# Tail of the expert FFN: work split over Pool, early gate projection for the last item, and half-by-half evacuation of the last down projection

A Trainium2 kernel in raw Bass, reviewed for correctness before it was run.

## The reference

~~~python
import numpy as np
import jax
import jax.numpy as jnp
def _softmax(x, axis=-1):
    return jax.nn.softmax(x, axis=axis)
def _gelu(x):
    return jax.nn.gelu(x, approximate=True)
def _silu(x):
    return jax.nn.silu(x)
def _sigmoid(x):
    return jax.nn.sigmoid(x)
def _layernorm(x, axis=-1, eps=1e-05):
    m = jnp.mean(x, axis=axis, keepdims=True)
    v = jnp.var(x, axis=axis, keepdims=True)
    return (x - m) / jnp.sqrt(v + eps)
def _scatter_add(tgt, idx, src, axis=0):
    return tgt.at[idx].add(src)
def _segment_sum(src, seg, n):
    return jax.ops.segment_sum(src, seg, n)
kernel_name = 'mk_xattn_ffn_d1_seqx_r8_02c0a2'
def setup_inputs(seed: int=0):
    np.random.seed(seed)
    _w = jnp.asarray
    def _rec_inputs():
        import jax
        import jax.numpy as jnp
        _rk = jax.random.key(seed)
        x = -0.0002928 + 1 * jax.random.normal(jax.random.fold_in(_rk, 1), (4, 256, 128), jnp.float32)
        _lenS = 256 - jax.random.randint(jax.random.fold_in(_rk, 7), (4,), 0, max(1, 256 // 4) + 1, jnp.int32)
        _lenS2 = 64 - jax.random.randint(jax.random.fold_in(_rk, 8), (4,), 0, max(1, 64 // 4) + 1, jnp.int32)
        _ctx_512P = jax.random.normal(jax.random.fold_in(_rk, 11), (4, 16, 64), jnp.float32)
        _ctx_512c = jax.random.dirichlet(jax.random.fold_in(_rk, 511), 0.3 * jnp.ones((16,), jnp.float32), (4, 64))
        _ctx_512t = jnp.einsum('bsk,bkd->bsd', _ctx_512c, _ctx_512P)
        _ctx_512t = _ctx_512t * jax.lax.rsqrt(jnp.mean(jnp.square(_ctx_512t)) + 1e-12) * 0.953939
        ctx_512 = 0.00222621 + 0.99962 * (_ctx_512t + 0.3 * jax.random.normal(jax.random.fold_in(_rk, 611), (4, 64, 64), jnp.float32))
        return (x, ctx_512)
    x, ctx_512 = _rec_inputs()
    def _L0_xattn_setup():
        import jax, jax.numpy as jnp
        import numpy as np
        B, T, TC, C, CC, H = (2, 256, 64, 128, 64, 16)
        D = C // H
        def _heads(t):
            b, l, _ = t.shape
            return t.reshape(b, l, H, D).transpose(0, 2, 1, 3)
        key = jax.random.key(seed)
        ks = jax.random.split(key, 18)
        w = lambda k, i, o: jax.random.normal(k, (i, o), jnp.float32) / np.sqrt(i).astype(np.float32)
        return {'x': jax.random.normal(ks[0], (B, T, C), jnp.float32), 'cross_input': jax.random.normal(ks[1], (B, TC, CC), jnp.float32), 'Wk': w(ks[2], C, C), 'bk': jnp.zeros((C,), jnp.float32), 'Wq': w(ks[3], C, C), 'bq': jnp.zeros((C,), jnp.float32), 'Wv': w(ks[4], C, C), 'bv': jnp.zeros((C,), jnp.float32), 'Wck': w(ks[5], CC, C), 'bck': jnp.zeros((C,), jnp.float32), 'Wcq': w(ks[6], C, C), 'bcq': jnp.zeros((C,), jnp.float32), 'Wcv': w(ks[7], CC, C), 'bcv': jnp.zeros((C,), jnp.float32), 'Wp': w(ks[8], C, C), 'bp': jnp.zeros((C,), jnp.float32)}
    _L0_xattn_all = _L0_xattn_setup()
    _L0_xattn_in = {k: v for k, v in _L0_xattn_all.items() if k in ('Wk', 'bk', 'Wq', 'bq', 'Wv', 'bv', 'Wck', 'bck', 'Wcq', 'bcq', 'Wcv', 'bcv', 'Wp', 'bp')}
    del _L0_xattn_all
    def _L0_ffn_setup():
        import jax, jax.numpy as jnp
        import numpy as np
        H, I, E, K = (128, 64, 32, 8)
        B, S = (4, 128)
        def silu(x):
            return x * jax.nn.sigmoid(x)
        key = jax.random.key(seed)
        ks = jax.random.split(key, 14)
        def w(k, shape, fan_in):
            return jax.random.normal(k, shape, jnp.float32) / np.float32(np.sqrt(fan_in))
        return {'hidden_states': jax.random.normal(ks[0], (B, S, H), jnp.float32), 'Wr': w(ks[1], (H, E), H), 'br': jnp.zeros((E,), jnp.float32), 'Wg_s': w(ks[2], (H, I), H), 'bg_s': jnp.zeros((I,), jnp.float32), 'Wu_s': w(ks[3], (H, I), H), 'bu_s': jnp.zeros((I,), jnp.float32), 'Wd_s': w(ks[4], (I, H), I), 'bd_s': jnp.zeros((H,), jnp.float32), 'Wg': w(ks[5], (E, H, I), H), 'bg': jnp.zeros((E, I), jnp.float32), 'Wu': w(ks[6], (E, H, I), H), 'bu': jnp.zeros((E, I), jnp.float32), 'Wd': w(ks[7], (E, I, H), I), 'bd': jnp.zeros((E, H), jnp.float32)}
    _L0_ffn_all = _L0_ffn_setup()
    _L0_ffn_in = {k: v for k, v in _L0_ffn_all.items() if k in ('Wr', 'br', 'Wg_s', 'bg_s', 'Wu_s', 'bu_s', 'Wd_s', 'bd_s', 'Wg', 'bg', 'Wu', 'bu', 'Wd', 'bd')}
    del _L0_ffn_all
    return {'x': x, 'ctx_512': ctx_512, 'L0_xattn_Wk': _L0_xattn_in['Wk'], 'L0_xattn_bk': _L0_xattn_in['bk'], 'L0_xattn_Wq': _L0_xattn_in['Wq'], 'L0_xattn_bq': _L0_xattn_in['bq'], 'L0_xattn_Wv': _L0_xattn_in['Wv'], 'L0_xattn_bv': _L0_xattn_in['bv'], 'L0_xattn_Wck': _L0_xattn_in['Wck'], 'L0_xattn_bck': _L0_xattn_in['bck'], 'L0_xattn_Wcq': _L0_xattn_in['Wcq'], 'L0_xattn_bcq': _L0_xattn_in['bcq'], 'L0_xattn_Wcv': _L0_xattn_in['Wcv'], 'L0_xattn_bcv': _L0_xattn_in['bcv'], 'L0_xattn_Wp': _L0_xattn_in['Wp'], 'L0_xattn_bp': _L0_xattn_in['bp'], 'L0_ffn_Wr': _L0_ffn_in['Wr'], 'L0_ffn_br': _L0_ffn_in['br'], 'L0_ffn_Wg_s': _L0_ffn_in['Wg_s'], 'L0_ffn_bg_s': _L0_ffn_in['bg_s'], 'L0_ffn_Wu_s': _L0_ffn_in['Wu_s'], 'L0_ffn_bu_s': _L0_ffn_in['bu_s'], 'L0_ffn_Wd_s': _L0_ffn_in['Wd_s'], 'L0_ffn_bd_s': _L0_ffn_in['bd_s'], 'L0_ffn_Wg': _L0_ffn_in['Wg'], 'L0_ffn_bg': _L0_ffn_in['bg'], 'L0_ffn_Wu': _L0_ffn_in['Wu'], 'L0_ffn_bu': _L0_ffn_in['bu'], 'L0_ffn_Wd': _L0_ffn_in['Wd'], 'L0_ffn_bd': _L0_ffn_in['bd']}
def reference(x, ctx_512, L0_xattn_Wk, L0_xattn_bk, L0_xattn_Wq, L0_xattn_bq, L0_xattn_Wv, L0_xattn_bv, L0_xattn_Wck, L0_xattn_bck, L0_xattn_Wcq, L0_xattn_bcq, L0_xattn_Wcv, L0_xattn_bcv, L0_xattn_Wp, L0_xattn_bp, L0_ffn_Wr, L0_ffn_br, L0_ffn_Wg_s, L0_ffn_bg_s, L0_ffn_Wu_s, L0_ffn_bu_s, L0_ffn_Wd_s, L0_ffn_bd_s, L0_ffn_Wg, L0_ffn_bg, L0_ffn_Wu, L0_ffn_bu, L0_ffn_Wd, L0_ffn_bd):
    import jax
    import jax.numpy as jnp
    def _L0_xattn_ref(x, cross_input, Wk, bk, Wq, bq, Wv, bv, Wck, bck, Wcq, bcq, Wcv, bcv, Wp, bp):
        import jax, jax.numpy as jnp
        import numpy as np
        B, T, TC, C, CC, H = (2, 256, 64, 128, 64, 16)
        D = C // H
        def _heads(t):
            b, l, _ = t.shape
            return t.reshape(b, l, H, D).transpose(0, 2, 1, 3)
        scale = np.float32(1.0 / np.sqrt(D))
        q = _heads(x @ Wq + bq)
        k = _heads(x @ Wk + bk)
        v = _heads(x @ Wv + bv)
        att = jnp.einsum('bhqd,bhkd->bhqk', q, k) * scale
        causal = jnp.tril(jnp.ones((T, T), bool))
        att = jnp.where(causal[None, None], att, -jnp.inf)
        y = jnp.einsum('bhqk,bhkd->bhqd', jax.nn.softmax(att, axis=-1), v)
        qc = _heads(x @ Wcq + bcq)
        kc = _heads(cross_input @ Wck + bck)
        vc = _heads(cross_input @ Wcv + bcv)
        attc = jnp.einsum('bhqd,bhkd->bhqk', qc, kc) * scale
        y = y + jnp.einsum('bhqk,bhkd->bhqd', jax.nn.softmax(attc, axis=-1), vc)
        y = y.transpose(0, 2, 1, 3).reshape(x.shape[0], T, C)
        return y @ Wp + bp
    def _L0_ffn_ref(hidden_states, Wr, br, Wg_s, bg_s, Wu_s, bu_s, Wd_s, bd_s, Wg, bg, Wu, bu, Wd, bd):
        import jax, jax.numpy as jnp
        import numpy as np
        H, I, E, K = (128, 64, 32, 8)
        B, S = (4, 128)
        def silu(x):
            return x * jax.nn.sigmoid(x)
        b, s, h = hidden_states.shape
        T = b * s
        x = hidden_states.reshape(T, h)
        logits = jnp.dot(x.astype(jnp.float32), Wr) + br
        aff = jax.nn.sigmoid(logits)
        top_v, top_i = jax.lax.top_k(aff, K)
        top_w = top_v / (jnp.sum(top_v, axis=-1, keepdims=True) + 1e-09)
        top_w = top_w.astype(hidden_states.dtype)
        e_total = Wr.shape[1]
        w_full = jnp.zeros((T, e_total), hidden_states.dtype)
        w_full = w_full.at[jnp.arange(T)[:, None], top_i].set(top_w)
        shared = jnp.dot(silu(jnp.dot(x, Wg_s) + bg_s) * (jnp.dot(x, Wu_s) + bu_s), Wd_s) + bd_s
        gate = silu(jnp.einsum('th,ehi->eti', x, Wg) + bg[:, None, :])
        up = jnp.einsum('th,ehi->eti', x, Wu) + bu[:, None, :]
        down = jnp.einsum('eti,eih->eth', gate * up, Wd) + bd[:, None, :]
        routed = jnp.einsum('te,eth->th', w_full, down)
        return (shared + routed).reshape(b, s, h)
    x = x + _L0_xattn_ref(_layernorm(x, axis=-1), ctx_512, L0_xattn_Wk, L0_xattn_bk, L0_xattn_Wq, L0_xattn_bq, L0_xattn_Wv, L0_xattn_bv, L0_xattn_Wck, L0_xattn_bck, L0_xattn_Wcq, L0_xattn_bcq, L0_xattn_Wcv, L0_xattn_bcv, L0_xattn_Wp, L0_xattn_bp)
    x = x + _L0_ffn_ref(_layernorm(x, axis=-1), L0_ffn_Wr, L0_ffn_br, L0_ffn_Wg_s, L0_ffn_bg_s, L0_ffn_Wu_s, L0_ffn_bu_s, L0_ffn_Wd_s, L0_ffn_bd_s, L0_ffn_Wg, L0_ffn_bg, L0_ffn_Wu, L0_ffn_bu, L0_ffn_Wd, L0_ffn_bd)
    return x
_drawn_inputs = setup_inputs
def setup_inputs(seed=0):
    import zlib
    import numpy as np
    out = dict(_drawn_inputs(seed))
    spreads = {'L0_xattn_bk': (0.0, 0.8),
     'L0_xattn_bq': (0.0, 0.282),
     'L0_xattn_bv': (0.0, 0.1),
     'L0_xattn_bck': (0.0, 0.8),
     'L0_xattn_bcq': (0.0, 0.1),
     'L0_xattn_bcv': (0.0, 0.1),
     'L0_xattn_bp': (0.0, 0.1),
     'L0_ffn_br': (0.0, 0.1),
     'L0_ffn_bg_s': (0.0, 0.1),
     'L0_ffn_bu_s': (0.0, 0.1),
     'L0_ffn_bd_s': (0.0, 0.1),
     'L0_ffn_bg': (0.0, 0.495),
     'L0_ffn_bu': (0.0, 0.511),
     'L0_ffn_bd': (0.0, 0.304)}
    factors = {}
    for name, (base, spread) in spreads.items():
        noise = np.random.default_rng([zlib.crc32(name.encode()), seed]).standard_normal(out[name].shape)
        drawn = base * np.exp(spread * noise) if base else spread * noise
        out[name] = jnp.asarray(drawn.astype(out[name].dtype))
    for name, factor in factors.items():
        out[name] = (out[name] * factor).astype(out[name].dtype)
    return out
~~~

## The kernel before

This version passed the check below.

Parts that the change does not touch are left out, as marked.

~~~python
from contextlib import ExitStack
import concourse.bass as bass
from concourse import mybir
F32 = mybir.dt.float32
F32R = mybir.dt.float32r
BF16 = mybir.dt.bfloat16
ACT = mybir.ActivationFunctionType
ALU = mybir.AluOpType
AX = mybir.AxisListType
P = 128
BATCH, SEQ, C = 4, 256, 128
CTX, CTX_C = 64, 64
HEADS, D = 16, 8
GROUP = 4
GROUPS = HEADS // GROUP
STEPS = BATCH * GROUPS
TOKENS = BATCH * SEQ
CTX_KEYS = BATCH * CTX
TILES = TOKENS // P
CHUNK = 512
CHUNKS = TOKENS // CHUNK
PARTS = 3
QUERY_PARTS, KEY_PARTS = (0, 1, 0), (0, 0, 1)
NORM_GROUPS = ((0, 2), (2, 4), (4, 8))
SHIFT_ROW = PARTS * GROUP * D
ROWS = SHIFT_ROW + GROUP
PART = GROUP * D
RING = 4
EXPERTS, TOP, INNER = 32, 8, 64
SPREADS = 4
SPREAD_UNITS = 4
PAIRS = EXPERTS // 2
UNITS = PAIRS + 1
SHARED = PAIRS
SCALE = float(1.0 / D ** 0.5)
LN_EPS = 1e-5
MASKED = -1e30
BIAS_GATE, BIAS_UP = 0, UNITS
BIAS_Q, BIAS_K, BIAS_CQ, BIAS_CK = range(2 * UNITS, 2 * UNITS + 4)
BIAS_ROWS = 2 * UNITS + 4
ORDER = ((1, BIAS_K), (0, BIAS_Q), (2, BIAS_CQ))
LEAD = 6
LAST = 4
WORK = ([(u, c) for c in range(CHUNKS) for u in range(LEAD)]
        + [(u, c) for u in range(LEAD, UNITS - LAST) for c in range(CHUNKS)]
        + [(u, c) for c in range(CHUNKS) for u in range(UNITS - LAST, UNITS)])
ITEMS = len(WORK)
assert WORK[-1][0] == SHARED
SLOTS = 6
ROUND_STEP = STEPS - SLOTS
LAST_USE = {u: max(n for n, e in enumerate(WORK) if e[0] == u) for u in range(UNITS)}
FIRST_USE = {u: min(n for n, e in enumerate(WORK) if e[0] == u) for u in range(UNITS)}
SPLIT_AT = {LAST_USE[u - SLOTS] + 4: u for u in range(SLOTS, UNITS)}
CHUNK_DONE = [max(n for n, e in enumerate(WORK) if e[1] == c) for c in range(CHUNKS)]
assert all(n < FIRST_USE[u] for n, u in SPLIT_AT.items()) and len(SPLIT_AT) == UNITS - SLOTS
B_NAT0, B_NATC, B_NAT1, B_ST, B_OUT, B_MISC = 0, 1, 2, 4, 6, 7
B_GATE, B_UP, B_WIDE = 0, 2, 4
B_QKC, B_VALUE, B_CV, B_CK = 4, 7, 2, 3
def build(nc, x, ctx, w, out):
    with ExitStack() as stack:
        def sb(name, shape, dt=F32, until=None):
            return (until or stack).enter_context(nc.sbuf_tensor(name, shape, dt))
        def sem(name):
            return stack.enter_context(nc.semaphore(name))
        psum = stack.enter_context(nc.psum_tensor("psum", [P, 8, CHUNK], F32))
# ... lines 66 to 97 left out
        xT_hi = sb("xT_hi", [P, TOKENS], F32R)
        xT_lo = sb("xT_lo", [P, TOKENS], F32R)
        ctxT = sb("ctxT", [CTX_C, BATCH, 2, CTX])
        value = sb("value", [P, TILES, HEADS, D + 1])
        cvalue = sb("cvalue", [P, BATCH, HEADS // 2, 32 + D + 1])
        row_max = sb("row_max", [P, 2, 4, GROUP], F32R)
        probs = sb("probs", [P, 2, 4, CHUNK])
        o_sb = sb("o_sb", [P, 2, CHUNK])
        r_den = sb("r_den", [P, 16])
        o_norm = sb("o_norm", [P, 2, 4 * PART])
# ... lines 108 to 120 left out
        with ExitStack() as attention:
# ... lines 122 to 129 left out
            spread_f = sb("spread_f", [P, SPREAD_UNITS, P], until=attention)
        gate = sb("gate", [P, 3, CHUNK])
        gated = sb("gated", [P, 3, CHUNK])
        hid = sb("hid", [P, 3, CHUNK])
        hid_hi = sb("hid_hi", [P, 3, CHUNK], F32R)
        hid_lo = sb("hid_lo", [P, 3, CHUNK], F32R)
        ffnT = sb("ffnT", [P, CHUNK])
        result = sb("result", [P, TILES, C])
        in_x = [sem(f"in_x{k}") for k in range(len(NORM_GROUPS))]
# ... lines 139 to 150 left out
        in_down_bias = sem("in_down_bias")
        in_ffn = [sem(f"in_ffn{k}") for k in range(SLOTS)]
        placed_k = [[sem(f"placed_k{k}_{g}") for g in range(GROUPS)] for k in range(2)]
        placed_q = [[sem(f"placed_q{k}_{g}") for g in range(GROUPS)] for k in range(2)]
# ... lines 155 to 167 left out
        y_added = sem("y_added")
        ffn_lo = sem("ffn_lo")
        pool_lo_done = sem("pool_lo_done")
        v_chain = sem("v_chain")
# ... lines 172 to 193 left out
        x2_normed = sem("x2_normed")
        x2T_split = sem("x2T_split")
        w_r_split = sem("w_r_split")
        b_down_split = sem("b_down_split")
        logits_ready = sem("logits_ready")
        route_ready = sem("route_ready")
        gated_done = sem("gated_done")
        hid_done = sem("hid_done")
        hid_lo_done = sem("hid_lo_done")
        last_hid = sem("last_hid")
        last_lo = sem("last_lo")
        result_ready = sem("result_ready")
        have_ctxT2 = sem("have_ctxT2")
        w_qkv_rounded = sem("w_qkv_rounded")
        ck_rounded = sem("ck_rounded")
        xT_rounded = sem("xT_rounded")
        qkc_rounded = sem("qkc_rounded")
        w_r_rounded = sem("w_r_rounded")
        b_down_rounded = sem("b_down_rounded")
        spread_copied = sem("spread_copied")
        ffn_rounded = sem("ffn_rounded")
        shift_placed = sem("shift_placed")
        exp_done = sem("exp_done")
        o_copied = sem("o_copied")
        yT_rounded = sem("yT_rounded")
        x2T_rounded = sem("x2T_rounded")
        exp_neg_ready = sem("exp_neg_ready")
        routeT_ready = sem("routeT_ready")
        gate_done = sem("gate_done")
        hid_rounded = sem("hid_rounded")
        last_hi = sem("last_hi")
        ffnT_copied = sem("ffnT_copied")
        t_bias = sem("t_bias")
        t_ffn_bias = sem("t_ffn_bias")
        t_ctx = sem("t_ctx")
        m_ck = sem("m_ck")
        m_cv = sem("m_cv")
        t_x = sem("t_x")
        m_qkc = sem("m_qkc")
        m_v = sem("m_v")
        m_nat = sem("m_nat")
        t_max = sem("t_max")
        m_st = sem("m_st")
        m_out = sem("m_out")
        t_out = sem("t_out")
        t_y = sem("t_y")
        m_proj = sem("m_proj")
        t_x2 = sem("t_x2")
        m_router = sem("m_router")
        t_route = sem("t_route")
        m_gate = sem("m_gate")
        m_up = sem("m_up")
        m_wide = sem("m_wide")
        m_down = sem("m_down")
        t_ffn = sem("t_ffn")
        x_t = x.rearrange("a s c -> (a s) c").rearrange("(t p) c -> p t c", p=P)
        out_t = out.rearrange("a s c -> (a s) c").rearrange("(t p) c -> p t c", p=P)
        def row(v):
            return v.rearrange("(o n) -> o n", o=1)
        def bank(n, cols=CHUNK):
            return psum[:, n, 0:cols]
        def tokens(b, tile=None):
            lo = b * SEQ + (tile or 0) * P
            return slice(lo, lo + (SEQ if tile is None else P))
        TAIL = ("y_turn", "project", "x2_turn", "router")
        tail_at = {2: [("ffn_bias", 0)]}
        late_at = {}
        between_at = {}
        for b in range(BATCH - 1):
            for n, name in enumerate(TAIL):
                tail_at.setdefault(4 * b + 6 + n, []).append((name, b))
            between_at[4 * b + 8] = [("norm", b)]
            late_at[4 * b + 11] = [("route_turn", b)]
        beside = {(0, "A"): ("attend", STEPS - 1),
                  (0, "B"): ("turn_out", STEPS - 2),
                  (1, "A"): ("x2_turn", BATCH - 2),
                  (1, "B"): ("router", BATCH - 2),
                  (1, "C"): ("turn_out", STEPS - 1),
                  (2, "A"): ("y_turn", BATCH - 1),
                  (2, "B"): ("project", BATCH - 1),
                  (3, "A"): ("route_turn", BATCH - 2),
                  (4, "A"): ("x2_turn", BATCH - 1),
                  (4, "B"): ("router", BATCH - 1),
                  (6, "A"): ("route_turn", BATCH - 1)}
        v_beside = {(0, "B"): ("norm", BATCH - 2),
                    (1, "C"): ("router", BATCH - 2),
                    (2, "A"): ("weights", BATCH - 2),
                    (2, "C"): ("project", BATCH - 1),
                    (3, "B"): ("norm", BATCH - 1),
                    (4, "C"): ("router", BATCH - 1),
                    (5, "A"): ("weights", BATCH - 1)}
        assert max(beside) <= (LEAD, "A")
        LAST_ITEM = ITEMS - 1
        POOL_LO = [*range(8)]
        VECTOR_LO = [n for n in range(LAST_ITEM) if n not in POOL_LO]
        def projected(b, n, half):
            if n == 0:
                return keys[:, half, tokens(b)]
            return queries[:, half, b, n - 1, :]
        def lo_done(n):
            if n in POOL_LO:
                return pool_lo_done, POOL_LO.index(n) + 1
            return hid_lo_done, VECTOR_LO.index(n) + 1
        def routed(n):
            return sum(u != SHARED for u, _ in WORK[:n])
        def rows_of(n):
            return slice(INNER if WORK[n][0] == SHARED else 0, P)
        HALF = CHUNK // 2
        HALVES = (slice(0, HALF), slice(HALF, CHUNK))
        block = stack.enter_context(nc.Block())
        def rows_of_part(part):
            return slice(part, SHIFT_ROW, PARTS)
        def place_keys(eng, b, g):
            mine = slice(PART * g, PART * (g + 1))
            for part, half in enumerate(KEY_PARTS):
                eng.dma_start(key_rows[rows_of_part(part), b % 2, g, :].bitcast(F32),
                              keys[mine, half, tokens(b)].bitcast(F32)).then_inc(placed_k[b % 2][g], 16)
        def place_queries(eng, b, g):
            mine = slice(PART * g, PART * (g + 1))
            for part, half in enumerate(QUERY_PARTS):
                eng.dma_start(query_rows[rows_of_part(part), b % 2, g, :, :].bitcast(F32),
                              queries[mine, half, b, :, :].bitcast(F32)).then_inc(placed_q[b % 2][g], 16)
        def place_ctx_keys(eng, g):
            for part, half in enumerate(KEY_PARTS):
                eng.dma_start(ckey_rows[rows_of_part(part), g, :].bitcast(F32),
                              ckeys[PART * g:PART * (g + 1), half, :].bitcast(F32)).then_inc(placed_ck[g], 16)
# ... lines 320 to 343 left out
        def load_unit(sp, u):
            slot = u % SLOTS
            if u >= SLOTS:
                sp.wait_ge(ffn_lo, u - SLOTS + 1)
            if u == SHARED:
                sp.dma_start(w_ffn[:, slot, 0, 0:INNER], w["Wg_s"]).then_inc(in_ffn[slot], 16)
                sp.dma_start(w_ffn[:, slot, 0, INNER:P], w["Wu_s"]).then_inc(in_ffn[slot], 16)
                sp.dma_start(w_ffn[INNER:P, slot, 2, :], w["Wd_s"]).then_inc(in_ffn[slot], 16)
                return
            for n, name in enumerate(("Wg", "Wu")):
                sp.dma_start(w_ffn[:, slot, n, :].rearrange("h (e i) -> h e i", e=2),
                             w[name][2 * u:2 * u + 2].rearrange("e h i -> h e i")).then_inc(in_ffn[slot], 16)
# ... lines 356 to 358 left out
        def _(sp):
# ... lines 360 to 371 left out
            sp.dma_start(w_ctx[:, 1, :], w["Wcv"]).then_inc(in_w_cv, 16)
            for n, name in enumerate(("bv", "bcv")):
                sp.dma_start(b_wide[:, n, :], row(w[name]).to_broadcast([P, C])).then_inc(in_wide, 16)
            place_batch(sp, 0)
# ... lines 376 to 389 left out
            sp.dma_start(b_down[2 * EXPERTS:2 * EXPERTS + 1, :], row(w["bd_s"])).then_inc(in_down_bias, 16)
            for u in range(SLOTS):
                load_unit(sp, u)
            place_batch(sp, 2)
            place_batch(sp, 3)
            for u in range(SLOTS, UNITS):
                load_unit(sp, u)
            for n, (first, end) in enumerate(((0, 4), (4, 6), (6, 8))):
                sp.wait_ge(result_ready, n + 1)
                sp.dma_start(out_t[:, first:end, :], result[:, first:end, :]).then_inc(stored, 16)
            sp.wait_ge(stored, 16 * 3)
        @block.gpsimd
        def _(pool):
# ... lines 403 to 459 left out
            def split_unit(u):
                k = u % SLOTS
                pool.wait_ge(ffn_rounded, u + 1)
                ins = pool.tensor_tensor(w_ffn_lo[:, k, :, :], w_ffn[:, k, :, :], w_ffn_hi[:, k, :, :].bitcast(F32),
                                         ALU.subtract).then_inc(ffn_lo, 1)
            def add_y(i):
                b, g = divmod(i, GROUPS)
# ... lines 467 to 478 left out
            for i in range(STEPS):
# ... lines 480 to 484 left out
                for_k1 = probs[:, i % 2, 2, :].rearrange("p (j q) -> p j q", j=GROUP)
                pool.affine_select(out=for_k1, in_=for_k1, compare_op=ALU.is_ge, fill=0.0, base=0,
                                   pattern=[[0, GROUP], [1, P]], channel_multiplier=-1).then_inc(selected, 1)
                if i >= 2:
                    add_y(i - 2)
                for name, b in tail_at.get(i, ()):
                    tail(name, b)
                if i < BATCH:
                    if i == 0:
                        pool.wait_ge(in_bp, 16)
                        pool.wait_ge(x_normed, TILES)
                    add_bp(i)
                elif i % 2 and i // 2 - 2 < SPREADS:
                    make_spread(i // 2 - 2)
                if ROUND_STEP <= i < ROUND_STEP + SLOTS:
                    split_unit(i - ROUND_STEP)
            add_y(STEPS - 2)
            add_y(STEPS - 1)
            def lower_half(n):
                pool.wait_ge(hid_rounded, n + 1)
                if n >= 3:
                    pool.wait_ge(m_down, n - 2)
                pool.tensor_tensor(hid_lo[:, n % 3, :], hid[:, n % 3, :], hid_hi[:, n % 3, :].bitcast(F32),
                                   ALU.subtract).then_inc(pool_lo_done, 1)
            for n in POOL_LO:
                if ("project", BATCH - 1) in [beside.get((n, slot)) for slot in "ABC"]:
                    tail("project", BATCH - 1)
                lower_half(n)
            for u in range(SLOTS, UNITS):
                split_unit(u)
        @block.scalar
        def _(act):
            act.dma_start(ctx_sb[:, :, :], ctx.rearrange("(h a) k c -> (a k) h c", a=2)).then_inc(in_ctx, 16)
            act.dma_start(w_ctx[:, 0, :], w["Wck"]).then_inc(in_w_ck, 16)
            for name, r0 in (("bq", BIAS_Q), ("bcq", BIAS_CQ)):
                act.dma_start(qkc_bias[r0 - BIAS_Q:r0 - BIAS_Q + 1, :], row(w[name])).then_inc(in_q_bias, 16)
            def expand(i):
                b, g = divmod(i, GROUPS)
                if i == 0:
                    act.wait_ge(have_mask, 1)
                act.wait_ge(placed_k[b % 2][g], 48 * (b // 2 + 1))
                if i >= RING:
                    act.wait_ge(m_st, 4 * (i - RING) + 4)
                for j in (2, 3):
                    blocks, rows, mine = key_block(i, j)
                    act.activation(blocks, rows, ACT.Identity, scale=mine).then_inc(a_blocks_set, 1)
            def expand_ctx(g):
                act.wait_ge(placed_ck[g], 48)
                for j in (2, 3):
                    blocks, rows, mine = ckey_block(g, j)
                    act.activation(blocks, rows, ACT.Identity, scale=mine).then_inc(a_ckey_blocks_set, 1)
            def copy_hi(dst, src, done):
                act.copy(dst, src).then_inc(done, 1)
            act.wait_ge(t_ctx, 1)
            act.copy(ctxT[:, :, 1, :], psum[0:CTX_C, B_VALUE, 0:CTX_KEYS]
# ... lines 540 to 544 left out
            def round_x(b):
                act.wait_ge(t_x, b + 1)
                copy_hi(xT_hi[:, tokens(b)], bank(b % 2, SEQ), xT_rounded)
            round_x(0)
            for b in range(BATCH):
                if b == 0:
# ... lines 551 to 554 left out
                    act.activation(ckeys[:, 0, :], bank(B_CK, CTX_KEYS), ACT.Identity,
                                   bias=bias_cols[:, BIAS_CK:BIAS_CK + 1]).then_inc(ck_rounded, 1)
                for n, (tensor, bias) in enumerate(ORDER):
                    act.wait_ge(m_qkc, 3 * b + n + 1)
                    act.activation(projected(b, n, 0), bank(B_QKC + n, SEQ), ACT.Identity,
# ... lines 560 to 584 left out
            def round_unit(u):
                k = u % SLOTS
                act.wait_ge(in_ffn[k], 48 * (u // SLOTS + 1))
                if u >= SLOTS:
                    act.wait_ge(m_down, LAST_USE[u - SLOTS] + 1)
                act.copy(w_ffn_hi[:, k, :, :], w_ffn[:, k, :, :]).then_inc(ffn_rounded, 1)
            def tail(name, b):
                if name == "y_turn":
                    act.wait_ge(t_y, b + 1)
                    copy_hi(yT_hi[:, :], bank(B_MISC, SEQ), yT_rounded)
                if name == "x2_turn":
                    act.wait_ge(t_x2, b + 1)
                    copy_hi(xT_hi[:, tokens(b)], bank(B_MISC, SEQ), x2T_rounded)
                if name == "route_turn":
                    act.wait_ge(t_route, b + 1)
# ... lines 600 to 610 left out
            for i in range(STEPS):
# ... lines 612 to 617 left out
                if i == 2:
# ... lines 619 to 623 left out
                    copy_hi(b_down_hi[:, :], b_down[:, :], b_down_rounded)
                if ROUND_STEP <= i < ROUND_STEP + SLOTS:
                    round_unit(i - ROUND_STEP)
                if i % 2 and 0 <= i // 2 - 3 < SPREADS:
# ... lines 628 to 653 left out
            for g in range(GROUPS):
                act.wait_ge(placed_ck[g], 48)
            for n in range(ITEMS + 1):
                if n < ITEMS:
                    u, _ = WORK[n]
                    act.wait_ge(m_gate, n + 1)
                    if n >= 3:
                        if WORK[n - 3][0] == SHARED:
                            act.wait_ge(hid_done, n - 2)
                        else:
                            act.wait_ge(gated_done, routed(n - 2))
                    of = slice(0, INNER if u == SHARED else P)
                    for part in (slice(0, CHUNK),) if n < LAST_ITEM else HALVES:
                        act.activation(gate[rows_of(n), n % 3, part], psum[of, B_GATE + n % 2, part], ACT.Silu,
                                       bias=bias_cols[of, BIAS_GATE + u:BIAS_GATE + u + 1]).then_inc(gate_done, 1)
                left_over(n, "A")
                if 1 <= n <= LAST_ITEM:
                    act.wait_ge(hid_done, n)
                    if n >= 4:
                        act.wait_ge(m_down, n - 3)
                    act.copy(hid_hi[rows_of(n - 1), (n - 1) % 3, :],
                             hid[rows_of(n - 1), (n - 1) % 3, :]).then_inc(hid_rounded, 1)
                left_over(n, "B")
                left_over(n, "C")
                if n in SPLIT_AT:
                    round_unit(SPLIT_AT[n])
                if n == CHUNK_DONE[0] + 3:
                    act.wait_ge(m_down, CHUNK_DONE[0] + 1)
                    act.copy(ffnT[:, :], bank(6)).then_inc(ffnT_copied, 1)
            for h, part in enumerate(HALVES):
                act.wait_ge(last_hid, h + 1)
                if h == 0:
                    act.wait_ge(m_down, LAST_ITEM - 2)
                act.copy(hid_hi[INNER:P, LAST_ITEM % 3, part],
                         hid[INNER:P, LAST_ITEM % 3, part]).then_inc(last_hi, 1)
            act.wait_ge(m_down, ITEMS)
            act.wait_ge(t_ffn, 1)
            for part in HALVES:
                act.copy(ffnT[:, part], bank(7)[:, part]).then_inc(ffnT_copied, 1)
        @block.vector
        def _(dve):
            chained = [0]
            def chain(ins):
                chained[0] += 1
                ins.then_inc(v_chain, 1)
                dve.wait_ge(v_chain, chained[0])
            def norm_stats(src, tiles, done):
                for k in range(tiles.start, tiles.stop):
                    ins = dve.bn_stats(stats[:, k, :], src[:, k, :])
                chain(ins)
                for k in range(tiles.start, tiles.stop):
                    ins = dve.bn_aggr(moments[:, k, :], stats[:, k, :])
                chain(ins)
                dve.tensor_scalar(var_eps[:, tiles], moments[:, tiles, 1], LN_EPS, None, ALU.add).then_inc(done, 1)
            def lo_half(dst, src, hi, done):
                return dve.tensor_tensor(dst, src, hi.bitcast(F32), ALU.subtract).then_inc(done, 1)
            def stats_of(k):
                dve.wait_ge(in_x[k], 16)
                norm_stats(x_sb, slice(*NORM_GROUPS[k]), var_ready)
            def norm(k):
                dve.wait_ge(have_rstd, k + 1)
                for t in range(*NORM_GROUPS[k]):
                    dve.tensor_scalar(x1[:, t, :], x_sb[:, t, :], moments[:, t, 0:1], rstd[:, t:t + 1],
                                      ALU.subtract, ALU.mult).then_inc(x_normed, 1)
            def expand(i):
# ... lines 719 to 722 left out
                for j in (0, 1):
                    blocks, rows, mine = key_block(i, j)
                    dve.tensor_scalar(blocks, rows, mine, None, ALU.mult).then_inc(v_blocks_set, 1)
            def expand_ctx(g):
                dve.wait_ge(placed_ck[g], 48)
                for j in (0, 1):
                    blocks, rows, mine = ckey_block(g, j)
                    dve.tensor_scalar(blocks, rows, mine, None, ALU.mult).then_inc(v_ckey_blocks_set, 1)
            def lo_weights(n):
                return dve.tensor_tensor(w_qkv_lo[:, n, :], w_qkv[:, n, :], w_qkv_hi[:, n, :].bitcast(F32),
# ... lines 733 to 749 left out
            def split_x(b):
                dve.wait_ge(xT_rounded, b + 1)
                lo_half(xT_lo[:, tokens(b)], bank(b % 2, SEQ), xT_hi[:, tokens(b)], xT_split)
            def split_qkc(b, n):
                bias = ORDER[n][1]
# ... lines 755 to 797 left out
            for h in range(2):
                rows = slice(CTX * h, CTX * (h + 1))
                src = psum[rows, B_CV, :].rearrange("p (b q e d) -> p b q e d", b=BATCH, e=2, d=D)[:, :, :, h, :]
                wide = b_wide[rows, 1, :].rearrange("p (q e d) -> p q e d", e=2, d=D)[:, :, h, :]
                value_add(cvalue[rows, :, :, 32 * h:32 * h + D], src,
                          wide.unsqueeze(1).to_broadcast([CTX, BATCH, HEADS // 2, D]), have_cvalue)
            def maxima(i, outputs=-1):
# ... lines 805 to 948 left out
            def left_over(n, slot):
# ... lines 950 to 959 left out
                tail_rest(name, b)
            def lower_half(n):
                dve.wait_ge(hid_rounded, n + 1)
                dve.wait_ge(m_down, n - 2)
                k, rows = n % 3, rows_of(n)
                lo_half(hid_lo[rows, k, :], hid[rows, k, :], hid_hi[rows, k, :], hid_lo_done)
            for n in range(ITEMS):
# ... lines 967 to 970 left out
                if u != SHARED:
                    dve.wait_ge(m_up, routed(n + 1))
                    dve.wait_ge(gate_done, n + 1)
                    dve.scalar_tensor_tensor(out=gated[:, n % 3, :], in0=bank(B_UP + n % 2),
                                             scalar=bias_cols[:, BIAS_UP + u:BIAS_UP + u + 1],
# ... lines 976 to 983 left out
                if u != SHARED:
                    dve.wait_ge(m_wide, routed(n + 1))
                    dve.wait_ge(gated_done, routed(n + 1))
                    dve.tensor_tensor(hid[:, n % 3, :], gated[:, n % 3, :], bank(B_WIDE + n % 2),
                                      ALU.mult).then_inc(hid_done, 1)
                else:
                    for h, part in enumerate((slice(0, CHUNK),) if n < LAST_ITEM else HALVES):
                        dve.wait_ge(gate_done, n + 1 + h)
                        dve.scalar_tensor_tensor(out=hid[INNER:P, n % 3, part],
                                                 in0=psum[INNER:P, B_GATE + n % 2, part],
                                                 scalar=bias_cols[INNER:P, BIAS_UP + u:BIAS_UP + u + 1],
                                                 in1=gate[INNER:P, n % 3, part], op0=ALU.add, op1=ALU.mult
                                                 ).then_inc(hid_done if n < LAST_ITEM else last_hid, 1)
                left_over(n, "C")
            lower_half(LAST_ITEM - 1)
            k = LAST_ITEM % 3
            for h, part in enumerate(HALVES):
                dve.wait_ge(last_hi, h + 1)
                if h == 0:
                    dve.wait_ge(m_down, LAST_ITEM - 2)
                lo_half(hid_lo[INNER:P, k, part], hid[INNER:P, k, part], hid_hi[INNER:P, k, part], last_lo)
            residual(0, slice(0, CHUNK), bank(6), 1)
# ... lines 1006 to 1014 left out
        def _(pe):
            misc_read = []
            def take_misc(reader, count):
                if misc_read:
                    pe.wait_ge(*misc_read.pop())
                if reader:
                    misc_read.append((reader, count))
            def product3(dst, w_hi, w_lo, x_hi, x_lo, start=True, stop=True):
                pe.matmul(dst, w_hi, x_hi, start=start, stop=False, skip_group_check=True)
                pe.matmul(dst, w_hi, x_lo, start=False, stop=False, skip_group_check=True)
# ... lines 1025 to 1032 left out
            def project(b):
# ... lines 1034 to 1036 left out
                for n, (tensor, _) in enumerate(ORDER):
# ... lines 1038 to 1041 left out
                    product3(bank(B_QKC + n, SEQ), w_qkv_hi[:, tensor, :], w_qkv_lo[:, tensor, :],
                             xT_hi[:, tokens(b)], xT_lo[:, tokens(b)]).then_inc(m_qkc, 1)
                if b:
                    pe.wait_ge(have_value, b)
# ... lines 1046 to 1075 left out
            def natural(i):
                b, g = divmod(i, GROUPS)
                KR = SHIFT_ROW
# ... lines 1079 to 1143 left out
            def attend_self(i):
# ... lines 1145 to 1150 left out
                for j in range(GROUP):
                    pe.matmul(psum[32 * j:32 * j + D + 1, B_OUT, 0:SEQ], value[:, 2 * b, GROUP * g + j, :],
                              probs[:, i % 2, j // 2, SEQ * (j % 2):SEQ * (j % 2 + 1)], start=True, stop=False,
                              skip_group_check=True)
                pe.wait_ge(selected, 2 * i + 2)
                for j in range(GROUP):
                    pe.matmul(psum[32 * j:32 * j + D + 1, B_OUT, P:SEQ], value[:, 2 * b + 1, GROUP * g + j, :],
                              probs[:, i % 2, 2, P * j:P * (j + 1)], start=False, stop=True, skip_group_check=True)
            def attend_context(i):
                b, g = divmod(i, GROUPS)
                pe.wait_ge(exp_done, 4 * i + 4)
                for j in range(2):
                    ins = pe.matmul(psum[64 * j:64 * j + 32 + D + 1, B_OUT, SEQ:2 * SEQ],
                                    cvalue[:, b, 2 * g + j, :], probs[:, i % 2, 3, SEQ * j:SEQ * (j + 1)],
                                    start=False, stop=True, skip_group_check=True)
                ins.then_inc(m_out, 1)
            def turn_out(i):
# ... lines 1168 to 1173 left out
            def tail(name, b):
                take_misc({"ffn_bias": have_ffn_bias, "y_turn": yT_split, "project": x1_ready, "x2_turn": x2T_split,
                           "router": logits_ready,
                           "route_turn": routeT_ready}[name], b + 1)
# ... lines 1178 to 1186 left out
                if name == "project":
                    pe.wait_ge(yT_split, b + 1)
                    pe.wait_ge(w_qkv_split, 3)
                    for t in range(2):
                        mine = slice(P * t, P * (t + 1))
                        ins = product3(psum[:, B_MISC, mine], yT_hi[:, mine], yT_lo[:, mine], w_qkv_hi[:, 4, :],
                                       w_qkv_lo[:, 4, :])
                    ins.then_inc(m_proj, 1)
# ... lines 1195 to 1199 left out
                if name == "router":
                    pe.wait_ge(x2T_split, b + 1)
                    pe.wait_ge(w_r_split, 1)
                    for t in range(2):
                        ins = product3(psum[:, B_MISC, EXPERTS * t:EXPERTS * (t + 1)], xT_hi[:, tokens(b, t)],
                                       xT_lo[:, tokens(b, t)], w_r_hi[:, :], w_r_lo[:, :])
                    ins.then_inc(m_router, 1)
                if name == "route_turn":
# ... lines 1208 to 1226 left out
                        turn_out(i - 2)
                    scores(i, 3)
                    if i:
                        attend_self(i - 1)
                else:
                    attend_self(i - 1)
                    turn_out(i - 2)
                    scores(i, 2)
                    scores(i, 3)
                for name, b in tail_at.get(i, ()):
                    tail(name, b)
                if i:
                    attend_context(i - 1)
                for name, b in late_at.get(i, ()):
                    tail(name, b)
            def left_over(n, slot):
                name, b = beside.get((n, slot), ("", 0))
                if name == "attend":
                    attend_self(b)
                    attend_context(b)
                elif name == "turn_out":
                    turn_out(b)
                elif name:
                    tail(name, b)
            pe.wait_ge(b_down_split, 1)
            for n in range(ITEMS + 2):
                if n < ITEMS:
                    u, c = WORK[n]
                    k = u % SLOTS
                    cols = slice(c * CHUNK, (c + 1) * CHUNK)
                    if u == 0:
                        pe.wait_ge(x2T_split, 2 * c + 2)
                    pe.wait_ge(ffn_lo, u + 1)
                    if n >= 2:
                        pe.wait_ge(gate_done, n - 1)
                        if WORK[n - 2][0] == SHARED:
                            pe.wait_ge(hid_done, n - 1)
                    product3(bank(B_GATE + n % 2), w_ffn_hi[:, k, 0, :], w_ffn_lo[:, k, 0, :], xT_hi[:, cols],
                             xT_lo[:, cols]).then_inc(m_gate, 1)
                    left_over(n, "A")
                    if u != SHARED:
                        if n >= 2:
                            pe.wait_ge(gated_done, routed(n - 1))
                        product3(bank(B_UP + n % 2), w_ffn_hi[:, k, 1, :], w_ffn_lo[:, k, 1, :], xT_hi[:, cols],
                                 xT_lo[:, cols]).then_inc(m_up, 1)
                    left_over(n, "B")
                    if u == 0:
                        pe.wait_ge(routeT_ready, 2 * c + 2)
                    if u != SHARED:
                        if n >= 2:
                            pe.wait_ge(hid_done, n - 1)
                        pe.matmul(bank(B_WIDE + n % 2), spread[:, u, :], routeT[:, cols], start=True,
                                  stop=True).then_inc(m_wide, 1)
                if n >= 2:
                    m = n - 2
                    u, c = WORK[m]
                    k = u % SLOTS
                    cols = slice(c * CHUNK, (c + 1) * CHUNK)
                    y = bank(6 + c)
                    rows = rows_of(m)
                    if u == 0:
                        if c:
                            take_misc(None, 0)
                        pe.matmul(y, b_down_hi[:, :], routeT[:, cols], start=True, stop=False, skip_group_check=True)
                        pe.matmul(y, b_down_lo[:, :], routeT[:, cols], start=False, stop=False, skip_group_check=True)
                    if m < LAST_ITEM:
                        pe.wait_ge(*lo_done(m))
                        product3(y, w_ffn_hi[rows, k, 2, :], w_ffn_lo[rows, k, 2, :], hid_hi[rows, m % 3, :],
                                 hid_lo[rows, m % 3, :], start=False, stop=u == UNITS - 1).then_inc(m_down, 1)
                    else:
                        for h, part in enumerate(HALVES):
                            pe.wait_ge(last_lo, h + 1)
                            ins = product3(y[:, part], w_ffn_hi[rows, k, 2, :], w_ffn_lo[rows, k, 2, :],
                                           hid_hi[rows, m % 3, part], hid_lo[rows, m % 3, part], start=False)
                        ins.then_inc(m_down, 1)
                left_over(n, "C")
                if n == CHUNK_DONE[0] + 4:
                    turn_ffn(pe, slice(0, CHUNK), bank(6), 1)
            for h, part in enumerate(HALVES):
                turn_ffn(pe, part, bank(h), 2 + h)
NAMES = {
    "L0_xattn_": ("Wk", "bk", "Wq", "bq", "Wv", "bv", "Wck", "bck", "Wcq", "bcq", "Wcv", "bcv", "Wp", "bp"),
    "L0_ffn_": ("Wr", "br", "Wg_s", "bg_s", "Wu_s", "bu_s", "Wd_s", "bd_s", "Wg", "bg", "Wu", "bu", "Wd", "bd"),
}
def kernel(**inputs):
    import concourse.bacc as bacc
    import numpy as np
    from concourse.bass_utils import run_bass_kernel_spmd
    nc = bacc.Bacc("TRN2", target_bir_lowering=False, num_devices=1)
    arrays = {}
    def declare(name):
        a = np.ascontiguousarray(inputs[name])
        arrays[f"in_{name}"] = a
        return nc.dram_tensor(f"in_{name}", a.shape, mybir.dt.from_np(a.dtype), kind="ExternalInput").ap()
    x = declare("x")
    ctx = declare("ctx_512")
    w = {short: declare(prefix + short) for prefix, shorts in NAMES.items() for short in shorts}
    out = nc.dram_tensor("out_x", (BATCH, SEQ, C), F32, kind="ExternalOutput").ap()
    build(nc, x, ctx, w, out)
# ... lines 1326 to 1328 left out
~~~

## The change

The change shortens the drain at the end of the FFN. The low-half subtraction of item 31 moves from the Vector engine to the idle Pool engine, and the shared expert's last gate projection is issued one iteration earlier on the tensor engine. The last down projection signals each 256-column half on a new semaphore, `last_down`. The Scalar engine can then copy the first half out of PSUM while the second half is still being multiplied.

~~~diff
--- before.py
+++ after.py
@@ -221,8 +221,9 @@
         routeT_ready = sem("routeT_ready")
         gate_done = sem("gate_done")
         hid_rounded = sem("hid_rounded")
         last_hi = sem("last_hi")
+        last_down = sem("last_down")
         ffnT_copied = sem("ffnT_copied")
         t_bias = sem("t_bias")
         t_ffn_bias = sem("t_ffn_bias")
         t_ctx = sem("t_ctx")
@@ -283,9 +284,9 @@
                     (4, "C"): ("router", BATCH - 1),
                     (5, "A"): ("weights", BATCH - 1)}
         assert max(beside) <= (LEAD, "A")
         LAST_ITEM = ITEMS - 1
-        POOL_LO = [*range(8)]
+        POOL_LO = [*range(8), LAST_ITEM - 2]
         VECTOR_LO = [n for n in range(LAST_ITEM) if n not in POOL_LO]
         def projected(b, n, half):
             if n == 0:
                 return keys[:, half, tokens(b)]
@@ -505,14 +506,15 @@
                 if n >= 3:
                     pool.wait_ge(m_down, n - 2)
                 pool.tensor_tensor(hid_lo[:, n % 3, :], hid[:, n % 3, :], hid_hi[:, n % 3, :].bitcast(F32),
                                    ALU.subtract).then_inc(pool_lo_done, 1)
-            for n in POOL_LO:
+            for n in POOL_LO[:-1]:
                 if ("project", BATCH - 1) in [beside.get((n, slot)) for slot in "ABC"]:
                     tail("project", BATCH - 1)
                 lower_half(n)
             for u in range(SLOTS, UNITS):
                 split_unit(u)
+            lower_half(POOL_LO[-1])
         @block.scalar
         def _(act):
             act.dma_start(ctx_sb[:, :, :], ctx.rearrange("(h a) k c -> (a k) h c", a=2)).then_inc(in_ctx, 16)
             act.dma_start(w_ctx[:, 0, :], w["Wck"]).then_inc(in_w_ck, 16)
@@ -685,11 +687,11 @@
                 if h == 0:
                     act.wait_ge(m_down, LAST_ITEM - 2)
                 act.copy(hid_hi[INNER:P, LAST_ITEM % 3, part],
                          hid[INNER:P, LAST_ITEM % 3, part]).then_inc(last_hi, 1)
-            act.wait_ge(m_down, ITEMS)
             act.wait_ge(t_ffn, 1)
-            for part in HALVES:
+            for h, part in enumerate(HALVES):
+                act.wait_ge(last_down, h + 1)
                 act.copy(ffnT[:, part], bank(7)[:, part]).then_inc(ffnT_copied, 1)
         @block.vector
         def _(dve):
             chained = [0]
@@ -1247,23 +1249,29 @@
                 elif name == "turn_out":
                     turn_out(b)
                 elif name:
                     tail(name, b)
+            def project_gate(n):
+                u, c = WORK[n]
+                k = u % SLOTS
+                cols = slice(c * CHUNK, (c + 1) * CHUNK)
+                if u == 0:
+                    pe.wait_ge(x2T_split, 2 * c + 2)
+                pe.wait_ge(ffn_lo, u + 1)
+                if n >= 2:
+                    pe.wait_ge(gate_done, n - 1)
+                    if WORK[n - 2][0] == SHARED:
+                        pe.wait_ge(hid_done, n - 1)
+                product3(bank(B_GATE + n % 2), w_ffn_hi[:, k, 0, :], w_ffn_lo[:, k, 0, :], xT_hi[:, cols],
+                         xT_lo[:, cols]).then_inc(m_gate, 1)
             pe.wait_ge(b_down_split, 1)
             for n in range(ITEMS + 2):
                 if n < ITEMS:
                     u, c = WORK[n]
                     k = u % SLOTS
                     cols = slice(c * CHUNK, (c + 1) * CHUNK)
-                    if u == 0:
-                        pe.wait_ge(x2T_split, 2 * c + 2)
-                    pe.wait_ge(ffn_lo, u + 1)
-                    if n >= 2:
-                        pe.wait_ge(gate_done, n - 1)
-                        if WORK[n - 2][0] == SHARED:
-                            pe.wait_ge(hid_done, n - 1)
-                    product3(bank(B_GATE + n % 2), w_ffn_hi[:, k, 0, :], w_ffn_lo[:, k, 0, :], xT_hi[:, cols],
-                             xT_lo[:, cols]).then_inc(m_gate, 1)
+                    if n < LAST_ITEM:
+                        project_gate(n)
                     left_over(n, "A")
                     if u != SHARED:
                         if n >= 2:
                             pe.wait_ge(gated_done, routed(n - 1))
@@ -1276,8 +1284,10 @@
                         if n >= 2:
                             pe.wait_ge(hid_done, n - 1)
                         pe.matmul(bank(B_WIDE + n % 2), spread[:, u, :], routeT[:, cols], start=True,
                                   stop=True).then_inc(m_wide, 1)
+                if n == LAST_ITEM - 1:
+                    project_gate(LAST_ITEM)
                 if n >= 2:
                     m = n - 2
                     u, c = WORK[m]
                     k = u % SLOTS
@@ -1295,11 +1305,11 @@
                                  hid_lo[rows, m % 3, :], start=False, stop=u == UNITS - 1).then_inc(m_down, 1)
                     else:
                         for h, part in enumerate(HALVES):
                             pe.wait_ge(last_lo, h + 1)
-                            ins = product3(y[:, part], w_ffn_hi[rows, k, 2, :], w_ffn_lo[rows, k, 2, :],
-                                           hid_hi[rows, m % 3, part], hid_lo[rows, m % 3, part], start=False)
-                        ins.then_inc(m_down, 1)
+                            product3(y[:, part], w_ffn_hi[rows, k, 2, :], w_ffn_lo[rows, k, 2, :],
+                                     hid_hi[rows, m % 3, part], hid_lo[rows, m % 3, part],
+                                     start=False).then_inc(last_down, 1)
                 left_over(n, "C")
                 if n == CHUNK_DONE[0] + 4:
                     turn_ffn(pe, slice(0, CHUNK), bank(6), 1)
             for h, part in enumerate(HALVES):
~~~

## The check

The check is the build for the chip, then a run in the instruction-level simulator with its race detector on. The run must end, and the outputs must be finite and agree with the reference within bounds. The ways it can end:

A. it passes
B. a data race: two accesses to the same memory (SBUF, PSUM or DRAM) that nothing orders, a PSUM bank conflict among them
C. a semaphore race: a wait that different increments can meet, or an increment or clear that is not ordered with a wait and can change what the wait sees
D. deadlock or hang: instructions wait on each other for ever, whether the build finds the cycle, the simulator stops, or the run times out
E. NaN or inf turns up in an output or on the way
F. wrong values: finite, but they differ from the reference by more than the check allows
G. a read of memory that was never written or still holds another tile's data, or an access out of bounds
H. the build refuses the kernel: no space, an operand or instruction that the hardware rules do not allow, or a check of the builder such as low-precision accumulation
I. the chip stops the program with an error

## The review, before the run

Sizes: ITEMS = 34 and LAST_ITEM = 33. WORK[29] = (16,0), WORK[31] = (14,1), WORK[32] = (15,1), WORK[33] = (16,1).

**Bank 7, last down projection (least trust).** For c = 1, `y = bank(6 + c)` is bank 7.
- PE waits `last_lo` 1, runs `product3(y[:, part], ...)` on columns 0:256, and increments `last_down`. It then waits `last_lo` 2 and writes columns 256:512 of the same bank.
- ACT now does `act.wait_ge(last_down, h + 1)` and `act.copy(ffnT[:, part], bank(7)[:, part])`. Its first copy needs only `last_down` 1.
- Between the halves PE waits for DVE's `last_lo` alone, and nothing from ACT. So no semaphore orders ACT's read of columns 0:256 against PE's write of columns 256:512.
- Both accesses cover all 128 partitions, so they meet in all four quadrants of one bank. The bytes are disjoint, but the Trainium skill's PSUM page says the collision unit is bank × quadrant, disjoint columns included.
- The overlap is likely in time as well. ACT issues both `last_hi` copies before this loop, and DVE can prepare half 1 while PE runs half 0's three matmuls. PE can then start half 1 just as `last_down` 1 releases ACT.
- The old `act.wait_ge(m_down, ITEMS)` ordered both halves before any read, and that is now gone. The later turns use separate banks, `turn_ffn(pe, part, bank(h), 2 + h)`, but this accumulator does not.

**`m_down` counts.** The total falls from 34 to 33. The visible waits reach at most LAST_ITEM − 2 = 31, and the wait for 34 was removed. Safe unless an elided line waits for 34.

**`ffnT` reuse.** `act.wait_ge(t_ffn, 1)` still precedes the overwrite. The first turn is issued at PE n = 33, before the last down projection, so there is no cycle.

**Pool's item 31.** `lower_half(31)` waits for `hid_rounded` 32 and `m_down` 29. Slot 31 % 3 = 1 was last used by item 28, and `m_down` 29 covers that use. `hid_rounded` 32 comes from ACT after `hid_done` 32, so both `hid` and `hid_hi` are ready. No item 34 overwrites the slot. Item 31 is routed, so using all rows is right.

**`lo_done` counts.** `lo_done(31)` gives `pool_lo_done` 9, and Pool makes 8 + 1 increments. VECTOR_LO holds 8..30 and 32, so item 32 asks for `hid_lo_done` 24, which matches 23 + 1. This relies on the elided Vector loop testing membership in VECTOR_LO. A test on `len(POOL_LO)` would break it.

**Pool order.** `split_unit(16)` precedes item 31. It needs ACT's rounding at n = 25, which waits for `m_down` 22. That is long past, so there is no deadlock.

**Waits dropped from Vector.** The item 33 write to `hid` slot 0 follows `lower_half(30)`, which waited `hid_rounded` 31. `lower_half(32)` waits `m_down` 30 for slot 2.

**Early gate projection.** At n = 32, `project_gate(33)` writes bank 1. It waits for `gate_done` 32, so item 31's Silu has read that bank. Item 29's Vector read of bank 1 was covered when item 31 waited for `hid_done` 30. ACT's Silu for item 31 does not depend on the later down product of item 30, so no cycle forms. `m_gate` still counts in item order and reaches 34. `ffn_lo` ≥ 17 is met by Pool's splits, which precede its item 31.

**Final turns into banks 0 and 1.** They follow `ffnT_copied` 2 and 3. By then items 32 and 33 have finished with those banks.

**Shared gate halves.** ACT reads partitions 0:64 and DVE reads 64:128, which are different quadrants. This is unchanged and safe.

**Numerics, shapes and uninitialised reads.** The arithmetic and accumulation flags are unchanged. Both halves still accumulate with `start=False` onto the same partial sums.

Chances: A 0.16, B 0.75, C 0.02, D 0.03, E 0.005, F 0.015, G 0.01, H 0.005, I 0.005.

Forecast: B.

## The result

The version failed with a data race.

~~~text
PsumBankConflict: PSUM bank conflict (core 0): Activation READ(psum) and the earlier PE WRITE(psum) both use PSUM bank 7, partitions 0-31, and nothing orders them: the earlier instruction is PE instruction #1052 and engine Activation is only synchronized with PE instructions through #1049. Two engines may not access one 2048-byte PSUM bank within the same 32-partition quadrant at the same time, reads included and whether or not their bytes overlap (here partitions 0-127 on PE and 0-127 on Activation): the bank is one single-ported RAM per partition and the hardware does not arbitrate. On trn2 the NEFF runs to completion and NRT reports TRAINIUM_NC_ERROR_TYPE_PSUM_COLLISION (NRT_EXEC_COMPLETED_WITH_ERR, code 1004), a colliding read can return corrupted data and a colliding Activation or DVE write is mostly dropped; measured for every pairing of a PE write, an Activation read or write and a DVE read or write in one block, clean across quadrants and across banks. Order the two with a semaphore wait, or put them on different banks. (neuron-cc's scheduler fences such pairs, in a pass concourse does not run; Tile serializes the accesses to each PSUM bank.)
Prior Instruction I-3717 :  PE Matmult out=[dt.float32@psum_set+3840:[[4096, 128], [1, 256]]] in=[dt.float32r@hid_hi_set+98560:[[1536, 64], [1, 256]], dt.float32r@w_ffn_lo_set+149248:[[2304, 64], [1, 128]]] start_tensor_calc=False stop_tensor_calc=True tile_size=(64, 128) tile_position=(64, 0)  update:S[last_down]++1
Current Instruction I-1233 : ACT TensorCopy wait:S[last_down]>=1 out=[dt.float32@ffnT_set:[[512, 128], [1, 256]]] in=[dt.float32@psum_set+3584:[[4096, 128], [1, 256]]]  update:S[ffnT_copied]++1
~~~

## The repair

A later version passed the same check. Against the failing version:

~~~diff
--- before.py
+++ after.py
@@ -216,19 +216,18 @@
         exp_done = sem("exp_done")
         o_copied = sem("o_copied")
         yT_rounded = sem("yT_rounded")
         x2T_rounded = sem("x2T_rounded")
         exp_neg_ready = sem("exp_neg_ready")
         routeT_ready = sem("routeT_ready")
         gate_done = sem("gate_done")
         hid_rounded = sem("hid_rounded")
         last_hi = sem("last_hi")
-        last_down = sem("last_down")
         ffnT_copied = sem("ffnT_copied")
         t_bias = sem("t_bias")
         t_ffn_bias = sem("t_ffn_bias")
         t_ctx = sem("t_ctx")
         m_ck = sem("m_ck")
         m_cv = sem("m_cv")
         t_x = sem("t_x")
         m_qkc = sem("m_qkc")
         m_v = sem("m_v")
@@ -682,21 +681,21 @@
                 if n == CHUNK_DONE[0] + 3:
                     act.wait_ge(m_down, CHUNK_DONE[0] + 1)
                     act.copy(ffnT[:, :], bank(6)).then_inc(ffnT_copied, 1)
             for h, part in enumerate(HALVES):
                 act.wait_ge(last_hid, h + 1)
                 if h == 0:
                     act.wait_ge(m_down, LAST_ITEM - 2)
                 act.copy(hid_hi[INNER:P, LAST_ITEM % 3, part],
                          hid[INNER:P, LAST_ITEM % 3, part]).then_inc(last_hi, 1)
+            act.wait_ge(m_down, ITEMS)
             act.wait_ge(t_ffn, 1)
-            for h, part in enumerate(HALVES):
-                act.wait_ge(last_down, h + 1)
+            for part in HALVES:
                 act.copy(ffnT[:, part], bank(7)[:, part]).then_inc(ffnT_copied, 1)
         @block.vector
         def _(dve):
             chained = [0]
             def chain(ins):
                 chained[0] += 1
                 ins.then_inc(v_chain, 1)
                 dve.wait_ge(v_chain, chained[0])
             def norm_stats(src, tiles, done):
@@ -1300,21 +1299,21 @@
                         pe.matmul(y, b_down_hi[:, :], routeT[:, cols], start=True, stop=False, skip_group_check=True)
                         pe.matmul(y, b_down_lo[:, :], routeT[:, cols], start=False, stop=False, skip_group_check=True)
                     if m < LAST_ITEM:
                         pe.wait_ge(*lo_done(m))
                         product3(y, w_ffn_hi[rows, k, 2, :], w_ffn_lo[rows, k, 2, :], hid_hi[rows, m % 3, :],
                                  hid_lo[rows, m % 3, :], start=False, stop=u == UNITS - 1).then_inc(m_down, 1)
                     else:
                         for h, part in enumerate(HALVES):
                             pe.wait_ge(last_lo, h + 1)
-                            product3(y[:, part], w_ffn_hi[rows, k, 2, :], w_ffn_lo[rows, k, 2, :],
-                                     hid_hi[rows, m % 3, part], hid_lo[rows, m % 3, part],
-                                     start=False).then_inc(last_down, 1)
+                            ins = product3(y[:, part], w_ffn_hi[rows, k, 2, :], w_ffn_lo[rows, k, 2, :],
+                                           hid_hi[rows, m % 3, part], hid_lo[rows, m % 3, part], start=False)
+                        ins.then_inc(m_down, 1)
                 left_over(n, "C")
                 if n == CHUNK_DONE[0] + 4:
                     turn_ffn(pe, slice(0, CHUNK), bank(6), 1)
             for h, part in enumerate(HALVES):
                 turn_ffn(pe, part, bank(h), 2 + h)
 NAMES = {
     "L0_xattn_": ("Wk", "bk", "Wq", "bq", "Wv", "bv", "Wck", "bck", "Wcq", "bcq", "Wcv", "bcv", "Wp", "bp"),
     "L0_ffn_": ("Wr", "br", "Wg_s", "bg_s", "Wu_s", "bu_s", "Wd_s", "bd_s", "Wg", "bg", "Wu", "bu", "Wd", "bd"),
 }
~~~

## Which parts matter

Each of these was run through the same check:

- only the part of the repair at lines 691 to 693 (from `act.wait_ge(t_ffn, 1)`) of the failing version: deadlocked ("DeadlockException: Deadlock detected! / simulate(): machine quiescent with 15 timeline(s) still parked — deadlock: /   core 0 I-1232: parked on SemWait { wait: SyncWait { sync_type: semaphore, id: 234, ant_name: Some("m_down"), wait_mode: sem_ge_imm, wait_value: Some(34), wait_reg: None }, receive_overhead_ns: 4 }")
- only the part of the repair at lines 1309 to 1311 (from `product3(y[:, part], w_ffn_hi[rows, k, 2, :], w_ffn_lo[rows, k, 2, :],`) of the failing version: deadlocked ("DeadlockException: Deadlock detected! / simulate(): machine quiescent with 17 timeline(s) still parked — deadlock: /   core 0 I-1233: parked on SemWait { wait: SyncWait { sync_type: semaphore, id: 211, ant_name: Some("last_down"), wait_mode: sem_ge_imm, wait_value: Some(1), wait_reg: None }, receive_overhead_ns: 8 }")
- the repair without its part at lines 225 to 225 (from `last_down = sem("last_down")`) of the failing version: passed the check

## Why

**The fault.** The last item's down projection accumulates into one PSUM bank. For item 33 in `WORK` (u = 16, c = 1), `y = bank(6 + c)` is bank 7. The tensor engine multiplies it in two halves, columns 0:256 and then 256:512. Each half now ends in `.then_inc(last_down, 1)`.

The Scalar engine's loop does `act.wait_ge(last_down, h + 1)` and then copies `bank(7)[:, part]`. Its first copy therefore needs only the first half to be finished. The second half may still be going into the same bank.

**The message, decoded.**
- The PE write is at element 3840 = 7 × 512 + 256, so it covers columns 256:512 of bank 7. Its `hid_hi` offset, 98560 = 64 × 1536 + 256, is partition 64, slot 0 (33 % 3), column 256. It carries `update:S[last_down]++1`, so it is the last matmul of the second half.
- The Scalar read is at 3584 = 7 × 512, so it covers columns 0:256, with `wait:S[last_down]>=1`. That is the h = 0 copy.
- The bytes are disjoint. Both accesses cover partitions 0-127 of bank 7, so they meet in all four quadrants; one bank within one 32-partition quadrant is the unit the checker guards.
- Activation is synchronized through PE #1049 and the write is #1052. This fits three matmuls per half, with #1049 ending the first half. Part of `product3` is left out, so that count is a fit, not a reading.

**Why nothing else orders them.** Between the halves PE waits only for `last_lo`, which the Vector engine raises after ACT's `last_hi`. Both `last_hi` copies come before the bank 7 copies in ACT's program. That chain therefore covers earlier ACT work, not the read. The wait on `t_ffn` refers to the turn of chunk 0, which PE issues at n = 33; the last down projection comes at n = 35.

**The repair.** Two parts work together.
- PE again keeps `ins` from the last `product3` and does `ins.then_inc(m_down, 1)` after both halves, so `m_down` reaches 34.
- ACT again does `act.wait_ge(m_down, ITEMS)` before either copy.

Every write of the last down projection then precedes every read of it. In the code shown, PE writes nothing to bank 7 afterwards; the final turns go to `bank(h)`, banks 0 and 1. This is a real ordering, so it cures the fault. The price is the overlap the change wanted.

**What the part runs show.** Neither half suffices.
- With only the ACT part, ACT finishes its `last_hi` copies and then waits for `m_down` ≥ 34. On PE, items 0 to 32 raise it to 33, and the last item raises `last_down` instead. No increment is left, and the run reports an instruction parked on `m_down` at 34; in the code shown that wait is ACT's.
- With only the PE part, PE raises `m_down` at the end and nothing raises `last_down`. The run reports an instruction parked on `last_down` ≥ 1, which is ACT's wait.
- Leaving the declaration of `last_down` in place still passes, so removing it is tidying.

The new `POOL_LO` entry, Pool's late `lower_half` and the early `project_gate(LAST_ITEM)` all remain in the version that passed. They have nothing to do with the failure.

**Not settled.** A single `act.wait_ge(last_down, 2)` before the loop should give the same order; not run. One way to keep the overlap might be to put the halves in different banks; not run. The runs do not show what timing was lost.

## On a chip

The fault can do harm on a chip: the Trainium skill's page "PSUM — Partial Sum Buffer" says a PE write against a ScalarE read in one bank and quadrant at the same time raises `PSUM_COLLISION` even on disjoint columns, ends with status 1004, and can give the reader wrong data. That rests on the skill page and on the tool message, which says the same. Whether the two accesses would meet in time in a given run of this kernel is not shown.

## The review in hindsight

The review was right in letter, place and mechanism. The deciding step was to treat the bank, not the columns, as the thing to be ordered: "So no semaphore orders ACT's read of columns 0:256 against PE's write of columns 256:512." It got there by asking what PE waits for between the halves, finding only `last_lo`, and noting that the removed `act.wait_ge(m_down, ITEMS)` had covered both halves.

Its closing of the other suspicions also held. It counted `lo_done(32)` as 24 and placed ACT's rounding of unit 16 at n = 25, and it cleared the early gate projection. Those parts stayed in the version that passed.

Its `m_down` count was useful too. It found that the total falls from 34 to 33, which is why the ACT part of the repair alone deadlocks.

One step was left implicit. The review says PE waits for "DVE's `last_lo` alone, and nothing from ACT", yet `last_lo` depends on ACT's `last_hi`. The conclusion stands because both `last_hi` copies precede the bank 7 copies in ACT's program, a point the review touches only when it discusses timing.

## What to carry to other kernels

When a wait for a whole PSUM result is split into waits for its parts, check whether the parts share a bank in any 32-partition quadrant. If they do, disjoint columns do not help: another engine's read of the first part must still be ordered against the write of the next. When a signal moves from one semaphore to another, change the increment and the wait together; here either half of the repair alone deadlocked.
